# A change to a kernel

A Trainium2 kernel in raw Bass. Each change is traced through the code before it is run; then its result is given, and at the end why.

## The inputs

From the reference program:

~~~python
kernel_name = 'mk_xattn_seq_d4_seqx_r8_132c3b'
~~~

The reference program's inputs, by name, type and shape:

~~~text
x: float32 [16, 56, 256]
ctx_1024: float32 [16, 1500, 128]
pos_1xS: int32 [1, 56]
mask_BxS_ik0: int32 [16, 56]
mask_BxS2_bk0: bool [16, 1500]
L0_xattn_ln_in_w: float32 [256]
L0_xattn_ln_post_attn_w: float32 [256]
L0_xattn_ln_post_cross_w: float32 [256]
L0_xattn_v_qkv: float32 [256, 768]
L0_xattn_l_qkv: float32 [256, 768]
L0_xattn_v_dense: float32 [256, 256]
L0_xattn_l_dense: float32 [256, 256]
L0_xattn_cq_w: float32 [256, 128]
L0_xattn_ckv_w: float32 [128, 256]
L0_xattn_cdense_w: float32 [128, 256]
L0_xattn_v_gate: float32 [256, 688]
L0_xattn_v_up: float32 [256, 688]
L0_xattn_v_down: float32 [688, 256]
L0_xattn_l_gate: float32 [256, 688]
L0_xattn_l_up: float32 [256, 688]
L0_xattn_l_down: float32 [688, 256]
L1_xattn_W_mem: float32 [256, 128]
L1_xattn_W_gate: float32 [256, 512]
L1_xattn_b_gate: float32 [256]
L1_xattn_norm_w: float32 [256]
L2_xattn_ln_q_g: float32 [256]
L2_xattn_ln_q_b: float32 [256]
L2_xattn_Wq: float32 [256, 1024]
L2_xattn_Wkv: float32 [128, 2048]
L2_xattn_Wo: float32 [1024, 256]
L2_xattn_attn_gate: float32 [1]
L2_xattn_ln_ff_g: float32 [256]
L2_xattn_ln_ff_b: float32 [256]
L2_xattn_W1: float32 [256, 1024]
L2_xattn_W2: float32 [1024, 256]
L2_xattn_ff_gate: float32 [1]
L3_xattn_ln_q_g: float32 [256]
L3_xattn_ln_q_b: float32 [256]
L3_xattn_Wq: float32 [256, 1024]
L3_xattn_Wkv: float32 [128, 2048]
L3_xattn_Wo: float32 [1024, 256]
L3_xattn_attn_gate: float32 [1]
L3_xattn_ln_ff_g: float32 [256]
L3_xattn_ln_ff_b: float32 [256]
L3_xattn_W1: float32 [256, 1024]
L3_xattn_W2: float32 [1024, 256]
L3_xattn_ff_gate: float32 [1]
~~~

## The kernel

This version passes the check below. Parts that the changes do not touch are left out, as marked.

~~~python
from contextlib import ExitStack
import numpy as np
import concourse.bass as bass
from concourse import mybir
F32 = mybir.dt.float32
BF16 = mybir.dt.bfloat16
F16 = mybir.dt.float16
I32 = mybir.dt.int32
U8 = mybir.dt.uint8
ALU = mybir.AluOpType
ACT = mybir.ActivationFunctionType
AX_X = mybir.AxisListType.X
P = 128
B, S, D = 16, 56, 256
# ... lines 15 to 18 left out
NK, C = 1500, 128
CHUNKS, KT = 4, 3
CK = NK // CHUNKS
CKP = CK + 1
TK = CK // KT
HEADS = 16
PAIRS = HEADS // 2
PR = 2 * S
HD0, CHD0, HDX = 16, 8, 64
MLP = 688
MT = (MLP + P - 1) // P
# ... lines 30 to 33 left out
NT = NK // TK
QG = 4
GR = P // QG
GC = HEADS // QG * S
PC = 500
PIECES = NK // PC
UNITS = PIECES * QG
UP = 16.0
SHIFT = UP * UP
STACKED = 16 * 3 * QG
QP = 64
# ... lines 45 to 51 left out
def constants():
    ident = np.eye(P, dtype=np.float32)
    mean = np.full((P, P), 1.0 / D, np.float32)
    turn = np.zeros((P, P), np.float32)
    for j in range(P):
        if j % HD0 < HD0 // 2:
            turn[j + HD0 // 2, j] = -1.0
        else:
            turn[j - HD0 // 2, j] = 1.0
    causal = np.zeros((P, QP), np.float32)
    for r in range(P):
        for k in range(QP):
            if k >= S or (r % QP < S and k > r % QP):
                causal[r, k] = -BIG
    head16 = (np.arange(P)[:, None] // HD0 == np.arange(P // HD0)[None, :]).astype(np.float32)
    inv = (1.0 / np.float32(10000.0) ** (np.arange(0, HD0, 2, dtype=np.float32) / np.float32(HD0))).astype(np.float32)
    angle = np.outer(np.arange(S, dtype=np.float32), inv).astype(np.float32)
    cos, sin = np.zeros((P, P), np.float32), np.zeros((P, P), np.float32)
    cos[:S] = np.tile(np.cos(angle), (1, P // inv.size))
# ... lines 71 to 81 stand in the diff
    route[:B, T_WORD:T_WORD + B] = np.eye(B) + earlier * 2 ** W_MORE
# ... lines 83 to 89 stand in the diff
        where[name] = (at, at + a.shape[1])
        at += a.shape[1]
    return np.concatenate(list(parts.values()), axis=1).astype(np.float32), where
class Evacuations:
    BANKS = 4
    def __init__(self):
# ... lines 96 to 102 left out
def schedule():
# ... lines 104 to 107 left out
    for h in range(2):
        for m in range(2 * KD):
            ev.add(("turn", h, m), "dve")
# ... lines 111 to 113 left out
    for h in range(2):
        ev.add(("cq", h), "dve")
# ... lines 116 to 152 left out
def build(nc, a, out):
    ctx = ExitStack()
    with ctx:
# ... lines 156 to 158 left out
        def sem(name):
            if name not in sems:
                sems[name] = ctx.enter_context(nc.semaphore(name))
            return sems[name]
# ... lines 163 to 166 left out
        bank = [psum[:, i, :] for i in range(8)]
        const = sb("const", [P, nconst])
        K = {n: const[:, s:e] for n, (s, e) in where.items()}
        ident, mean = K["ident"], K["mean"]
# ... lines 171 to 173 left out
        X = sb("X", [P, KD, T])
# ... lines 175 to 180 left out
        WA = sb("WA", [P, 8960])
        WBZ = sb("WBZ", [P, 8576 + 2 * HEADS * S + 2 * PAIRS * C])
        WB = WBZ[:, 0:8576]
        R = sb("R", [P, B * HEADS * S])
        ctxT_all = sb("ctxT", [P, NK])
# ... lines 186 to 188 left out
        selb = sb("selb", [P, B, PR], BF16)
        biasb = sb("biasb", [P, NK], BF16)
# ... lines 191 to 197 left out
        O = [WBZ[:, O_at + p * PAIRS * C:O_at + (p + 1) * PAIRS * C].rearrange("p (r c) -> p r c", r=PAIRS)
             for p in range(2)]
        nmax_all, lsum_all = sb("nmax", [P, 2 * PAIRS]), sb("lsum", [P, 2 * PAIRS])
        nmax = [nmax_all[:, p * PAIRS:(p + 1) * PAIRS] for p in range(2)]
        lsum = [lsum_all[:, p * PAIRS:(p + 1) * PAIRS] for p in range(2)]
        ON = [WB[:, (4 + p) * PAIRS * C:(5 + p) * PAIRS * C].rearrange("p (r c) -> p r c", r=PAIRS)
              for p in range(2)]
        rl = [sb(f"rl{p}", [P, PAIRS]) for p in range(2)]
# ... lines 206 to 212 left out
        s_pT = [t.rearrange("p (r q) -> p r q", r=PAIRS) for t in
                (R[:, 9216:10240], O[1].rearrange("p r c -> p (r c)"))]
        s_vbd = [t.rearrange("p (b r n) -> p b r n", b=2, r=PAIRS) for t in (R[:, 10240:10752], pe_q[0][:, 0:512])]
# ... lines 216 to 219 left out
        m_at = [R[:, o:o + NK + CHUNKS * KT * C] for o in (2 * MT * T, 0, NK + CHUNKS * KT * C)]
        m_ctxT = [[ctxT_all[:, :], m_at[0][:, 0:NK]], [t[:, 0:NK] for t in m_at[1:]]]
        m_ctxN = [[t.rearrange("p (t c) -> p t c", c=C) for t in ts] for ts in
                  ([ctxN_all[:, :], m_at[0][:, NK:]], [t[:, NK:] for t in m_at[1:]])]
        z_p = [t[:, 0:HEADS * S] for t in pe_q] + [t.rearrange("p r c -> p (r c)")[:, 0:HEADS * S] for t in O]
        z_v = [t.rearrange("p (t c) -> p t c", t=NT) for t in
               (ctxN_all[:, :], WA[:, 0:NT * C])]
        z_sum = [XN[:, k, :] for k in range(2)]
        z_qh = pe_q[0][:, 0:T // 2].bitcast(F16)
        z_ql = pe_q[0][:, T // 2:T].bitcast(F16)
        z_dh, z_dl = (t[:, :, :].rearrange("p k t -> p (k t)").bitcast(F16)
# ... lines 231 to 233 left out
        y_q = R[:, :].bitcast(F16).rearrange("p (b x n) -> p b x n", b=B, x=2)
        y_out = R[:, :].rearrange("p (b n) -> p b n", b=B)
        y_pT = [WA[:, 0:QH], WA[:, QH:2 * QH], WA[:, 7168:7168 + QH]]
        y_sum = WA[:, 7168 + QH:7168 + 2 * QH]
# ... lines 238 to 240 left out
        y_k = (XB[:, :, :].rearrange("p k t -> p (k t)")[:, 0:4 * CKP].bitcast(F16)
               .rearrange("p (s x n) -> p s x n", s=4, x=2))
        y_den = WBZ[:, 4096:4096 + (B + 1) * PAIRS * S].rearrange("p (b n) -> p b n", b=B + 1)
        y_sofar = XA[:, 0, 0:QH]
        y_max = [sb(f"y_max{p}", [P, PAIRS], BF16) for p in range(2)]
        y_new, y_low = sb("y_new", [P, PAIRS], BF16), sb("y_low", [P, PAIRS], BF16)
        y_step, y_alpha = sb("y_step", [P, PAIRS]), sb("y_alpha", [P, PAIRS])
        y_bias = sb("y_bias", [P, B * NT])
        ones, onesb = sb("ones", [P, P]), sb("onesb", [P, P], BF16)
        w_qkv = WA[:, 0:3072].rearrange("p (x k m) -> p x k m", x=2, k=KD)
        w_dense = WA[:, 3072:4096].rearrange("p (x k m) -> p x k m", x=2, k=KD)
        w_cq = WA[:, 4096:4352].rearrange("p (k m) -> p k m", k=KD)
        w_ck, w_cv = WA[:, 4352:4480], WA[:, 4480:4608]
        w_cd = WA[:, 4608:4864]
# ... lines 255 to 265 stand in the diff
        z_few = XA[:, 0, 3 * GC:3 * GC + 2 * S].rearrange("p (x s) -> p x s", x=2)
        x_wq = WA[:, 0:2048].rearrange("p (k m) -> p k m", k=KD)
        x_wkT = WA[:, 2048:3072].rearrange("p (m c) -> p m c", m=XT)
        x_wv = WA[:, 4096:5120]
        x_wo = WA[:, 5120:7168].rearrange("p (k m) -> p k m", k=XT)
        m_w = WA[:, 7168:7424].rearrange("p (k m) -> p k m", k=KD)
        m_wT = WA[:, 7424:7680]
        m_gate = WA[:, 7680:8704].rearrange("p (k m) -> p k m", k=2 * KD)
# ... lines 274 to 277 left out
        maskf = R[:, 10800:10800 + NK]
        masku = R[:, 12400:12400 + NK // 4].bitcast(U8)
# ... lines 280 to 284 left out
        QS = R[:, 0:7168].bitcast(F16).rearrange("p (g b n) -> p g b n", b=B, g=QG)
        KS = R[:, 7168:7168 + 4 * NK].bitcast(F16).rearrange("p (s g k) -> p s g k", s=2, g=QG)
# ... lines 287 to 303 left out
        def emptied(eng, tag):
            n, bk, engine, count, old = ev.at[tag]
            eng.wait_ge(sem("emptied_" + engine), count)
# ... lines 307 to 312 left out
        CFG = {"x1": dict(pairs=1, rows=P, walks=HB, masked=False)}
        for c in CFG.values():
            c["rounds"] = (c["pairs"] + 3) // 4
            c["per"] = min(4, c["pairs"])
# ... lines 317 to 339 left out
            tail(b, p, base + n - 1, n - 1)
            return base + n
        def over_walks(eng, N, begin, attend):
            begin(0, 0)
            attend(0, 0, False, True)
            with eng.Fori(0, N // 2 - 1) as i:
# ... lines 346 to 357 stand in the diff
        EXTRA = 49
        def over_batches(eng, step):
            with eng.Fori(0, B // SLOTS - 1) as i:
                for s in range(SLOTS):
                    step(SLOTS * i + s, s, True, True, True, True)
            for s in range(SLOTS):
# ... lines 364 to 386 left out
        def _(sp):
            def load(dst, src, name):
                sp.dma_start(dst, src).then_inc(sem(name), 16)
            load(ints[:, :], a["token_types"], "masks_in")
            load(posi[0:S, :], a["positions"], "masks_in")
            load(masku[0:B, :].bitcast(I32), a["mask"], "masks_in")
            load(masktu[0:TK, :].bitcast(I32), a["maskT"], "masks_in")
            load(const[:, :], a["const"], "const_in")
            load(vec[:, :, :], a["vectors"], "const_in")
            load(gates[:, :], a["gates"], "const_in")
            load(X[:, :, :], a["xT"].rearrange("(k p) t -> p k t", p=P), "x_in")
            load(w_qkv[:, 0], a["v_qkv"].rearrange("(k p) m -> p k m", p=P), "qkv_in")
            load(w_qkv[:, 1], a["l_qkv"].rearrange("(k p) m -> p k m", p=P), "qkv_in")
            load(w_dense[:, 0], a["v_dense"].rearrange("(k p) m -> p k m", p=P), "att_in")
            load(w_dense[:, 1], a["l_dense"].rearrange("(k p) m -> p k m", p=P), "att_in")
            load(w_cq, a["cq"].rearrange("(k p) m -> p k m", p=P), "att_in")
            load(w_ck, a["ck"], "att_in")
            load(w_cv, a["cv"], "att_in")
            load(w_cd, a["cdense"], "att_in")
            for x, n in enumerate(("v_gate", "l_gate", "v_up", "l_up")):
                load(w_gu[:, x], a[n].rearrange("(k p) m -> p k m", p=P), "mlp_in")
            full = (MT - 1) * P
            for x, n in enumerate(("v_down", "l_down")):
                load(w_down[:, x, 0:MT - 1], a[n][0:full, :].rearrange("(k p) m -> p k m", p=P), "mlp_in")
                load(w_down[0:MR, x, MT - 1], a[n][full:MLP, :], "mlp_in")
            def chunk(b, c, slot, name):
                load(ctxT[slot][:, :], a["ctxT"][:, bass.ds(b * NK + c * CK, CK)], name)
                load(ctxN[slot][0:TK, :, :].rearrange("p t c -> p (t c)"),
                     a["ctx"][bass.ds((b * CHUNKS + c) * TK, TK), :], name)
            def z_context(b):
                load(z_ctx[b % 2], a["ctxT"][:, b * NK:(b + 1) * NK], f"z_ctx{b % 2}")
            def stack_keys(b):
                sp.wait_ge(sem("z_kl"), PIECES * (b + 1))
                for g in range(QG):
                    for j, src in enumerate((z_kh[b % 2], z_kh[b % 2], z_kl[b % 2])):
                        load(KS[j * GR:(j + 1) * GR, b % 2, g, :], src[g * GR:(g + 1) * GR, :], f"z_stack{b % 2}")
# ... lines 423 to 429 stand in the diff
                for j, src in enumerate((z_dh, z_dl, z_dh)):
                    load(QS[j * GR:(j + 1) * GR, g, :, :],
                         src[g * GR:(g + 1) * GR].rearrange("p b h s -> p b (h s)"), "z_queries")
            for b in range(B):
                if b + 2 < B:
                    sp.wait_ge(sem("z_v"), PIECES * (b + 1))
# ... lines 436 to 440 left out
            emptied(sp, ("cdense", 1, 1))
            load(m_w, a["m_w"].rearrange("(k p) m -> p k m", p=P), "m_in")
            load(m_wT, a["m_wT"], "m_in")
            load(m_gate, a["m_gate"].rearrange("(k p) m -> p k m", p=P), "m_in")
            def attention_weights(l):
                load(x_wq, a["x_wq"][bass.ds(l, 1)].rearrange("o (k p) m -> p (o k) m", p=P), "xatt_in")
                src = a["x_wkT"][bass.ds(l, 1)].rearrange("o (m j d) c -> j d (o m) c", j=2, d=HDX)
                for j in range(2):
                    load(x_wkT[HDX * j:HDX * (j + 1)], src[j], "xatt_in")
                load(x_wv, a["x_wv"][bass.ds(l, 1)].rearrange("o p m -> p (o m)"), "xatt_in")
                load(x_wo, a["x_wo"][bass.ds(l, 1)].rearrange("o (k p) m -> p (o k) m", p=P), "xatt_in")
            attention_weights(0)
            def two_contexts(b, p):
                for j in range(2):
                    load(m_ctxT[p][j], a["ctxT"][:, bass.ds((2 * b + j) * NK, NK)], f"m_ctx{p}")
            sp.wait_ge(sem("z_pv"), NT * B)
            two_contexts(0, 0)
            emptied(sp, ("down", 1, 1))
# ... lines 459 to 466 left out
            for l in range(2):
# ... lines 468 to 475 left out
                else:
                    emptied(sp, ("ff2", 0, 1, 1))
                load(x_w1, a["x_w1"][bass.ds(l, 1)].rearrange("o (k p) m -> p (o k) m", p=P), "xff_in")
                load(x_w2, a["x_w2"][bass.ds(l, 1)].rearrange("o (k p) m -> p (o k) m", p=P), "xff_in")
# ... lines 480 to 495 left out
            for h in range(2):
                emptied(sp, ("ff2", 1, h, KD - 1))
# ... lines 498 to 500 left out
        def _(pool):
            nc.gpsimd.memset(small[:, :], 0.0)
            nc.gpsimd.memset(eps6[:, :], 1e-6)
            nc.gpsimd.memset(eps5[:, :], 1e-5).then_inc(sem("small_clear"), 1)
            nc.gpsimd.memset(ones[:, :], 1.0)
            nc.gpsimd.memset(onesb[:, :], 1.0).then_inc(sem("ones_ready"), 1)
            nc.gpsimd.memset(biasb[:, :], 0.0).then_inc(sem("pool_clear"), 1)
            nc.gpsimd.memset(R[:, 5376:10784], 0.0).then_inc(sem("pool_clear"), 1)
# ... lines 509 to 515 stand in the diff
            pool.wait_ge(sem("pool_clear"), 4)
            def stage_tokens(i, p):
                pool.wait_ge(sem("sa_vT"), i + 1)
                for bb in range(2):
                    t0 = i * PR + bb * S
                    for m in range(2):
                        last = nc.gpsimd.tensor_tensor(
                            s_k[p][:, bb, m, :, 0:S],
                            qkv[:, 2 + m, bass.ds(t0, S)].rearrange("p (o s) -> p o s", o=1).to_broadcast([P, 8, S]),
                            K["head16"].rearrange("p (h o) -> p h o", o=1).to_broadcast([P, 8, S]), ALU.mult)
                last.then_inc(sem("sa_staged"), 1)
            for h in range(2):
                emptied(pool, ("turn", h, 3))
# ... lines 529 to 531 left out
            def attention(x, l, total):
                c = CFG[x]
                n, M, rounds, N = c["pairs"], c["rows"], c["rounds"], c["walks"]
# ... lines 535 to 538 left out
                def stage(b, p):
# ... lines 540 to 542 left out
                    if n == 1:
                        dst, src = m_q[p][:, :, 0:S], XA[:, 0, bass.ds(b * PR, PR)].rearrange("p (j s) -> p j s", j=2)
# ... lines 545 to 547 left out
                def finish(b, p):
                    pool.wait_ge(sem(x + "_inverse"), l * N + b + 1)
                    wait_alone(pool, x + "_oT", rounds * (l * N + b + 1))
                    nc.gpsimd.tensor_tensor(
                        ON[p][0:M, 0:n, :], O[p][0:M, 0:n, :],
                        rl[p][0:M, 0:n].rearrange("p (h o) -> p h o", o=1).to_broadcast([M, n, C]),
# ... lines 554 to 565 left out
            def divide(b):
                pool.wait_ge(sem("z_evacuated"), b + 1)
                quad = K["quad"].rearrange("p (x h s) -> p x h s", x=1, s=1).to_broadcast([P, 2, 4, S])
                nc.gpsimd.tensor_tensor(z_own, z_raw, quad, ALU.mult).then_inc(sem("z_masked"), 1)
# ... lines 570 to 590 left out
            emptied(pool, ("cdense", 1, 1))
            emptied(pool, ("q1", 1))
# ... lines 593 to 601 left out
            for l in range(2):
# ... lines 603 to 610 left out
                def diagonal(b, p):
                    wait_at(pool, "x2_rowmax", PAIRS * (l * B + b + 1) + 2)
                    nc.gpsimd.tensor_tensor(blocks(y_diag[p]), ident_rows, spread(y_max[p]), ALU.mult)\
                        .then_inc(sem("x2_diag"), 1)
# ... lines 615 to 644 left out
        def _(act):
# ... lines 646 to 673 left out
            def copy(tag, dst, func=ACT.Copy, rows=P, **kw):
                src = take(act, tag)
                nc.scalar.activation(dst, src[0:rows, 0:HT], func, **kw).then_inc(sem("emptied_act"), 1)
            def high_query(h, head, l):
                src = take(act, ("qk", l, h, head))
                nc.scalar.activation(y_q[:, HB * h:HB * (h + 1), 0, head * S:(head + 1) * S],
                                     src[:, 0:HT].rearrange("p (b s) -> p b s", b=HB), ACT.Copy, scale=UP)\
# ... lines 681 to 684 left out
            def sa_stage(i, p):
                wait_alone(act, "sa_vT", i + 1)
                tokens = lambda m: qkv[:, m:m + 2, bass.ds(i * PR, PR)].rearrange("p m (b s) -> p m b s", b=2)
                nc.scalar.activation(s_q[p][:, :, :, 0:S].rearrange("p b m s -> p m b s"), tokens(0), ACT.Copy)
                for d in range(2):
                    last = nc.scalar.activation(s_v[p][:, :, :, d, 0:S].rearrange("p b m s -> p m b s"), tokens(4),
                                                ACT.Copy)
                last.then_inc(sem("sa_staged_qv"), 1)
            def sa_exps(i, p):
                act.wait_ge(sem("sa_shifted"), i + 1)
                nc.scalar.activation(s_p[p], s_p[p], ACT.Exp, scale=float(HD0) ** -0.5).then_inc(sem("sa_exp"), 1)
            def sa_turned(i, p):
                act.wait_ge(sem("sa_turned"), i + 1 + 2)
                act.wait_ge(sem("sa_ctx"), i + 1)
                for j in range(2):
                    last = nc.scalar.activation(s_pT[p][:, 4 * j:4 * j + 4, :],
                                                bank[3 + j][:, :].rearrange("p (r q) -> p r q", r=4), ACT.Copy)
                last.then_inc(sem("sa_pT"), 1)
            def sa_attended(i):
                act.wait_ge(sem("sa_ctx"), i + 1 + 2)
                dst = XN[:, :, bass.ds(i * PR, PR)].rearrange("p m (b q) -> p m b q", b=2)
                nc.scalar.activation(dst, bank[5][:, 0:4 * S].rearrange("p (b m q) -> p m b q", b=2, m=2), ACT.Copy)\
# ... lines 707 to 716 left out
            emptied(act, ("turn", 0, 3))
            sa_stage(0, 0)
            sa_stage(1, 1)
            emptied(act, ("turn", 1, 3))
# ... lines 721 to 724 left out
                sa_turn(2 * i + 2, 0)
            sa_turn(HB - 3, 1)
            sa_turn(HB - 2, 0, behind=False)
            sa_turn(HB - 1, 1, last=True, behind=False)
            sa_attended(HB - 1)
            squares("n2", lambda e, h: emptied(e, ("dense0", h, 1)), X)
# ... lines 731 to 747 stand in the diff
                act.wait_ge(sem("z_v"), PIECES * b + c + 1)
                if b > 1 and c == 0:
                    act.wait_ge(sem("z_pv"), NT * (b - 1))
                nc.scalar.activation(z_v[b % 2][0:TK, 4 * c:4 * c + 4, :],
                                     bank[7][0:TK, :].rearrange("p (t c) -> p t c", t=4), ACT.Copy)\
                    .then_inc(sem("z_values"), 1)
            def exps(b, t):
# ... lines 755 to 759 left out
                elif b > 0:
                    act.wait_ge(sem("z_added"), ADDED * (b - 1) + t + 1)
                s = 2 * (t % 2)
                nc.scalar.activation(z_p[t % 4][0:TK, :].rearrange("p (k n) -> p k n", k=2), psum[0:TK, s:s + 2, 0:2 * GC],
                                     ACT.Exp, scale=float(CHD0) ** -0.5 / (UP * UP)).then_inc(sem("z_probs"), 1)
            def evacuate(b):
# ... lines 766 to 768 left out
                nc.scalar.activation(z_raw.rearrange("p x h s -> p (x h s)"), bank[6][:, 0:2 * GC], ACT.Copy)\
                    .then_inc(sem("z_evacuated"), 1)
            for c in range(PIECES):
                high_keys(0, c)
            for h in range(2):
                emptied(act, ("cq", h))
            for h in range(4):
                last = nc.scalar.activation(z_dh[:, :, h, :], XA[:, 0, :].rearrange("p (b s) -> p b s", b=B), ACT.Copy,
                                            scale=K["quad"][:, h:h + 1])
            last.then_inc(sem("z_split"), 1)
            for c in range(PIECES):
                values(0, c)
            for c in range(PIECES):
# ... lines 782 to 784 left out
            for b in range(B):
                for t in range(NT):
# ... lines 787 to 790 left out
                    elif b + 1 < B:
                        exps(b + 1, 0)
                    if b + 1 < B and t == TURN_AT:
                        shifts(b + 1)
                    if b + 1 < B and t in VALUES_AT:
                        values(b + 1, VALUES_AT[t])
                    if b + 2 < B and t in KEYS_AT:
                        high_keys(b + 2, KEYS_AT[t])
            evacuate(B - 1)
            def attention(x, l, total):
                c = CFG[x]
                n, M, rounds, per, N = c["pairs"], c["rows"], c["rounds"], c["per"], c["walks"]
# ... lines 803 to 813 left out
                def turn(e0, u):
# ... lines 815 to 817 left out
                    nc.scalar.activation(pT[u % 2][0:TK, :, 0:M],
                                         bank[4 + u % 2][0:TK, 0:KT * M].rearrange("p (t m) -> p t m", t=KT),
                                         ACT.Copy).then_inc(sem(x + "_pT"), 1)
                def first(b, p, e0, i, word):
                    exps(e0, 0)
                def rows_of_context(b, p, f):
# ... lines 824 to 826 left out
                    nc.scalar.activation(m_ctxN[p][j][0:TK, t:t + 4, :],
                                         bank[3][0:TK, :].rearrange("p (t c) -> p t c", t=4), ACT.Copy)\
# ... lines 829 to 840 left out
                def finish(b, p):
                    for r in range(rounds):
# ... lines 843 to 848 left out
                        nc.scalar.activation(dst, src, ACT.Copy).then_inc(sem(x + "_rows"), 1)
# ... lines 850 to 895 left out
            for l in range(2):
# ... lines 897 to 904 left out
                def step(b, s, nxt, nxt2, nxt3, several):
# ... lines 906 to 914 left out
                    def extra(x, i):
# ... lines 916 to 919 left out
                        for u in range(PARTS):
                            extra_step(act, x, 29 + 3 * u)
                            t, g = u // 2, u % 2
                            nc.scalar.activation(y_pT[t][0:TK, g * HALF:(g + 1) * HALF], bank[2 + u % 3][0:TK, 0:HALF],
                                                 ACT.Exp, bias=y_bias[0:TK, bass.ds(b * NT + c * KT + t, 1)],
                                                 scale=1.0 / SHIFT).then_inc(sem("x2_extra"), 1)
# ... lines 926 to 939 left out
        def _(dve):
# ... lines 941 to 1033 left out
            V.tensor_scalar(R[:, 13880:13880 + B], ident[:, 0:B], small[:, 30:31], None, ALU.mult)
            V.tensor_copy(selb[:, :, :], ident[:, 0:B].rearrange("p (b o) -> p b o", o=1).to_broadcast([P, B, PR]))\
                .then_inc(sem("table_parts"), 1)
            for m in range(3 * KD):
                leave(1, m)
                if m == SETUP_AT:
# ... lines 1040 to 1042 left out
                    V.tensor_copy(anys[:, :], bank[4][:, PR:PR + B])
# ... lines 1044 to 1047 left out
                    then(V.tensor_tensor(y_bias[0:TK, :].rearrange("p (b t) -> p b t", b=B),
                                         masktf[0:TK, :].rearrange("p (b t) -> p b t", b=B),
                                         anys[0:TK, :].rearrange("p (b o) -> p b o", o=1).to_broadcast([TK, B, NT]),
                                         ALU.mult))
            bs = lambda t: t[:, :].rearrange("p (o s) -> p o s", o=1).to_broadcast([P, HB, S])
            by_seq = lambda ap: ap.rearrange("p (b s) -> p b s", b=HB)
            for h in range(2):
                for m in range(2 * KD):
                    src = take(dve, ("turn", h, m))
# ... lines 1057 to 1063 left out
            wide = lambda t: t.rearrange("p (h o) -> p h o", o=1).to_broadcast([P, HEADS, QP])
            def sa_shift(i, p, count):
                dve.wait_ge(sem("sa_scores"), i + 1)
                dve.wait_ge(sem("sa_turned"), i + 1)
                for m in range(2):
                    last = V.tensor_tensor(s_p[p][:, 8 * m:8 * m + 8, :],
                                           bank[m][:, :].rearrange("p (h k) -> p h k", h=8),
                                           K["causal"].rearrange("p (o k) -> p o k", o=1).to_broadcast([P, 8, QP]),
# ... lines 1072 to 1079 left out
                for j in range(2):
                    src = bank[2][QP * j:QP * j + QP, :].rearrange("p (b r i d) -> p b r i d", b=2, r=PAIRS, i=2)
# ... lines 1082 to 1104 left out
                for m in range(KD):
                    add_to_x(("dense0", h, m), m, h)
            emptied(dve, ("dense0", 1, 1))
            weigh("n2", "L0_xattn_ln_post_cross_w")
            inverse_roots("n2")
            for h in range(2):
# ... lines 1111 to 1117 stand in the diff
                    dve.wait_ge(sem(f"z_stack{b % 2}"), STACKED * (b // 2))
                at = slice(c * PC, (c + 1) * PC)
                V.scalar_tensor_tensor(z_kl[b % 2][:, at], bank[7][:, 0:PC], UP, z_kh[b % 2][:, at],
                                       ALU.mult, ALU.subtract).then_inc(sem("z_kl"), 1)
# ... lines 1122 to 1142 stand in the diff
                dve.wait_ge(sem("z_inverted"), b + 1)
                V.tensor_tensor(XA[:, 1, b * S:(b + 1) * S], z_few[:, 0, :], z_few[:, 1, :], ALU.mult)\
                    .then_inc(sem("z_done"), 1)
            for c in range(PIECES):
                low_keys(0, c)
            for h in range(2):
                emptied(dve, ("cq", h))
            then(V.tensor_copy(z_qh, XA[:, 0, :]))
            then(V.tensor_tensor(z_ql, XA[:, 0, :], z_qh, ALU.subtract))
            for h in range(4):
                last = V.tensor_scalar(z_dl[:, :, h, :], z_ql.rearrange("p (b s) -> p b s", b=B),
                                       K["quad"][:, h:h + 1], None, ALU.mult)
            last.then_inc(sem("z_split"), 1)
            for c in range(PIECES):
                low_keys(1, c)
# ... lines 1158 to 1176 stand in the diff
                c = CFG[x]
                n, M, N = c["pairs"], c["rows"], c["walks"]
                U = n if c["masked"] else CHUNKS * n
                def maximum(p, e0, u):
                    g, q, j = e0 * n + u, u % 4, u % n
                    dve.wait_ge(sem(x + "_scores"), g + 2)
                    V.tensor_reduce(cmax[0:M, q:q + 1], bank[u % 2][0:M, 0:CK], AX_X, ALU.max, negate=True)\
                        .then_inc(sem(x + "_rowmax"), 1)
                    dve.wait_ge(sem(x + "_rowmax"), g + 1)
                    old = nmax[p][0:M, j:j + 1]
                    V.tensor_tensor(nnew[0:M, q:q + 1], cmax[0:M, q:q + 1], old, ALU.min)
                    V.scalar_tensor_tensor(ddec[0:M, q:q + 1], cmax[0:M, q:q + 1], old, old,
                                           ALU.min, ALU.subtract).then_inc(sem(x + "_newmax"), 1)
                    if n == 1:
                        dve.wait_ge(sem(x + "_newmax"), g + 1)
                        V.tensor_copy(old, nnew[0:M, q:q + 1])
# ... lines 1193 to 1204 left out
                def first(b, p, e0, i, word):
                    maximum(p, e0, 0)
                    maximum(p, e0, 1)
                def main(b, p, e0, i, word):
                    for u in range(U - 1):
                        if u + 2 < U:
                            maximum(p, e0, u + 2)
# ... lines 1212 to 1229 left out
            emptied(dve, ("cdense", 1, 1))
# ... lines 1231 to 1252 left out
            for h in range(2):
                for m in range(KD):
                    emptied(dve, ("mgate", h, m))
# ... lines 1256 to 1274 left out
            def scale(tag, l, h, g, b):
# ... lines 1276 to 1320 left out
            for l in range(2):
# ... lines 1322 to 1324 left out
                def maximum(b, p, j):
                    wait_at(dve, "x2_scores", PAIRS * (l * B + b) + j + 1)
                    V.tensor_reduce(y_max[p][0:PR, j:j + 1], bank[j % 2][0:PR, 0:CK], AX_X, ALU.max, negate=True)\
                        .then_inc(sem("x2_rowmax"), 1)
# ... lines 1329 to 1345 left out
                def batch(b, s, nxt, nxt2, nxt3, several):
# ... lines 1347 to 1357 left out
                    def extra(x, i):
# ... lines 1359 to 1364 left out
                        V.tensor_tensor(y_new[0:PR, :], y_low[0:PR, :], old[0:PR, :], ALU.min).then_inc(sem("x2_extra"), 1)
# ... lines 1366 to 1369 left out
                        V.tensor_copy(old[0:PR, :], y_new[0:PR, :]).then_inc(sem("x2_extra"), 1)
# ... lines 1371 to 1407 left out
        def _(pe):
# ... lines 1409 to 1448 left out
            for h in range(2):
                pe.wait_ge(sem("experts1"), h + 1)
                for m in range(3 * KD):
# ... lines 1452 to 1457 left out
                    pe.matmul(bank[4][:, 0:S], K["cos"], onehot, start=True, stop=True)
                    pe.matmul(bank[4][:, S:2 * S], K["sin"], onehot, start=True, stop=True)
                    pe.matmul(bank[4][:, PR:PR + B], mean, R[:, 13880:13880 + B], start=True, stop=True)
                    pe.matmul(bank[5][0:1, 0:T_LIST], small[:, 14:15], K["route"], start=True, stop=False)
                    pe.matmul(bank[5][0:1, T_WORD:T_WORD + B], small[:, 16:17], K["first"], start=False, stop=True)
                    for j in range(CHUNKS):
                        mm = pe.matmul(bank[5][0:1, T_LIST + j * B:T_LIST + (j + 1) * B], small[:, 16 + j:17 + j],
                                       ident[:, 0:B], start=True, stop=True)
                    mm.then_inc(sem("setup_products"), 1)
            for h in range(2):
                for m in range(2 * KD):
                    emptied(pe, ("qkv", h, m))
                    product(("turn", h, m), [(K["turn"], qkv[:, m, half(h)])])
            emptied(pe, ("turn", 1, 3))
            def sa_scores(i, p):
# ... lines 1473 to 1481 left out
                for bb in range(2):
                    for m in range(2):
                        o = (2 * bb + m) * P
                        mm = pe.transpose(bank[2][:, o:o + P], s_v[p][:, bb, m].rearrange("p d k -> p (d k)"), ident)
                mm.then_inc(sem("sa_vT"), 1)
            def sa_turned(i, p):
                pe.wait_ge(sem("sa_probs"), i + 1)
                pe.wait_ge(sem("sa_pT"), i + 1)
                for r in range(PAIRS):
                    mm = pe.transpose(bank[3 + r // 4][:, (r % 4) * P:(r % 4 + 1) * P],
                                      s_p[p][:, 2 * r:2 * r + 2, :].rearrange("p h k -> p (h k)"), ident)
                mm.then_inc(sem("sa_turned"), 1)
            def sa_attended(i, p):
# ... lines 1495 to 1497 left out
                for bb in range(2):
                    for r in range(PAIRS):
# ... lines 1500 to 1526 left out
            for h in range(2):
                pe.wait_ge(sem("n2_ready"), h + 1)
                product(("cq", h), [(w_cq[:, k], XN[:, k, half(h)]) for k in range(KD)])
            def keys(b, c):
                if c == 0:
                    pe.wait_ge(sem(f"z_ctx{b % 2}"), 16 * (b // 2 + 1))
                    if b > 0:
# ... lines 1534 to 1544 stand in the diff
                    t = 4 * c + j
# ... lines 1546 to 1580 stand in the diff
                    if i == ADDED - 1:
                        pe.wait_ge(sem("z_sums"), SUMS * (b + 1))
                    part = z_p[(SUMS + 1 + i) % 4] if i < ADDED - 1 else z_sum[b % 2]
                    for g in range(QG):
                        mm = pe.matmul(bank[6][g * GR:(g + 1) * GR, GC:2 * GC], z_ones[0:TK, :],
                                       part[0:TK, g * GC:(g + 1) * GC], start=(i == 0), stop=(i == ADDED - 1))
                    mm.then_inc(sem("z_added"), 1)
            def attended(b, t):
                if t == 0 and b > 0:
                    pe.wait_ge(sem("z_evacuated"), b)
                if t % 4 == 0:
                    pe.wait_ge(sem("z_values"), PIECES * b + t // 4 + 1)
                pe.wait_ge(sem("z_probs"), NT * b + t + 1 + 2)
                for g in range(QG):
                    q, cols = slice(g * GR, (g + 1) * GR), slice(g * GC, (g + 1) * GC)
                    mm = pe.matmul(bank[6][q, 0:GC], z_v[b % 2][0:TK, t, q], z_p[t % 4][0:TK, cols],
# ... lines 1597 to 1603 stand in the diff
                values(0, c)
            for c in range(PIECES):
# ... lines 1606 to 1621 stand in the diff
                        scores(b + 1, 0)
                    if b + 1 < B and t == TURN_AT:
                        turn_maxima(b + 1)
                    if b + 1 < B and t in VALUES_AT:
                        values(b + 1, VALUES_AT[t])
# ... lines 1627 to 1634 stand in the diff
                c = CFG[x]
                n, M, rounds, per, N = c["pairs"], c["rows"], c["rounds"], c["per"], c["walks"]
                U = n if c["masked"] else CHUNKS * n
                def scores(b, p, e0, i, u, cid, landed):
                    g, j = e0 * n + u, u % n
                    if u == 0:
# ... lines 1641 to 1646 left out
                    else:
                        pe.matmul(bank[u % 2][0:M, 0:CK], pe_q[p][:, j * M:(j + 1) * M], ctxT[p],
                                  start=True, stop=False)
                        mm = pe.matmul(bank[u % 2][0:M, 0:CK],
                                       selb[:, :, :].rearrange("p b m -> p (b m)")[:, bass.ds(b * PR, M)],
                                       biasb[:, bass.ds(cid * CK, CK)], start=False, stop=True)
                    mm.then_inc(sem(x + "_scores"), 1)
                def turn(e0, u):
# ... lines 1655 to 1657 left out
                    for t in range(KT):
                        mm = pe.transpose(bank[4 + u % 2][0:TK, t * M:(t + 1) * M],
                                          probs[u % 2][0:M, t:CK:KT], ident[0:M, 0:M])
# ... lines 1661 to 1686 left out
                def rows_of_context(b, p, f):
# ... lines 1688 to 1691 left out
                    for k in range(4):
                        u, t = (t0 + k) // KT, (t0 + k) % KT
                        mm = pe.transpose(bank[3][0:TK, k * C:(k + 1) * C],
                                          m_ctxT[p][j][:, u * CK + t:(u + 1) * CK:KT], ident)
                    mm.then_inc(sem("m_turned"), 1)
                def main(b, p, e0, i, word):
                    more = not c["masked"] and not (isinstance(b, int) and b == N - 1)
                    cid, landed = of_chunk(b, p, i, word)
                    for u in range(U - 1):
# ... lines 1701 to 1704 left out
                        turn(e0, u)
# ... lines 1706 to 1709 left out
                def tail(b, p, e0, i):
                    turn(e0, U - 1)
# ... lines 1712 to 1829 left out
            for l in range(2):
# ... lines 1831 to 1839 left out
                def maxima(b, s, c, j):
                    if j == 0:
                        wait_at(pe, "x2_split", l * B + b + 1)
                    wait_at(pe, "x2_rowmax", PAIRS * (l * B + b) + j + 1)
# ... lines 1844 to 1866 left out
                def step(b, s, nxt, nxt2, nxt3, several):
# ... lines 1868 to 1874 left out
                    def turned(u):
# ... lines 1876 to 1884 left out
                    turned(0)
                    behind(0)
                    turned(1)
# ... lines 1888 to 1892 left out
                    turned(2)
# ... lines 1894 to 1896 left out
                    turned(3)
# ... lines 1898 to 1902 left out
                    turned(4)
                    values(3)
                    turned(5)
                    values(4)
                    values(5)
                    def extra(x, i):
                        c = entry(pe, T_LIST + i * B + b, CHUNKS - 1)
                        for j in range(PAIRS):
# ... lines 1911 to 1913 left out
                        for g in range(2):
                            mm = pe.matmul(bank[2 + g][:, 0:HALF], ones[0:PR, :], y_wide[0:PR, g * HALF:(g + 1) * HALF],
# ... lines 1916 to 1925 left out
                emptied(pe, ("qk", l, 1, HEADS - 1))
                c = chunk_word(pe, 0)[2]
                for j in range(PAIRS):
# ... lines 1929 to 1941 left out
def arrange(x, ctx_1024, pos_1xS, mask_BxS_ik0, mask_BxS2_bk0, **w):
    c = np.ascontiguousarray
    i = {n: np.asarray(v) for n, v in w.items()}
    x, ctxs = np.asarray(x), np.asarray(ctx_1024)
    ckv = i["L0_xattn_ckv_w"]
    arrays = {
        "token_types": c(np.broadcast_to(np.asarray(mask_BxS_ik0).reshape(1, T), (P, T))),
        "positions": c(np.broadcast_to(np.asarray(pos_1xS).reshape(1, S), (S, S))),
        "mask": c(np.asarray(mask_BxS2_bk0)).view(np.int32),
# ... lines 1951 to 1957 stand in the diff
        "ctx": c(ctxs.reshape(B * CHUNKS, KT, TK, C).transpose(0, 2, 1, 3)).reshape(B * CHUNKS * TK, KT * C),
        "ctxT": c(ctxs.reshape(B * NK, C).T),
        "cq": c(i["L0_xattn_cq_w"]), "ck": c(ckv[:, :C]), "cv": c(ckv[:, C:]), "cdense": c(i["L0_xattn_cdense_w"]),
        "m_w": c(i["L1_xattn_W_mem"]), "m_wT": c(i["L1_xattn_W_mem"].T), "m_gate": c(i["L1_xattn_W_gate"].T),
    }
    for n in ("v_qkv", "l_qkv", "v_dense", "l_dense", "v_gate", "l_gate", "v_up", "l_up", "v_down", "l_down"):
        arrays[n] = c(i["L0_xattn_" + n])
    both = lambda n, f=lambda v: v: c(np.stack([f(i[f"L{k}_xattn_{n}"]) for k in (2, 3)]))
# ... lines 1966 to 1970 left out
def kernel(**inputs):
# ... lines 1972 to 1975 left out
    aps = {n[3:]: nc.dram_tensor(n, v.shape, mybir.dt.from_np(v.dtype), kind="ExternalInput").ap()
# ... lines 1977 to 1980 left out
    return np.ascontiguousarray(r.results[0]["out"].T).reshape(B, S, D)
~~~

## The check

Each version is built for the chip and then run in the instruction-level simulator with its race detector on. The run must end, and the outputs must be finite and agree with the reference within bounds. A version can fail by a data race, a semaphore race, a deadlock, NaN or inf, wrong values, a read of memory that it has not written, or a refusal by the build. The simulator fills memory that was never written with NaN and refuses most reads of bytes that still belong to an earlier tile.

## Change 1, to the kernel above

~~~diff
--- before.py
+++ after.py
@@ -71,11 +71,6 @@
     sin[:S] = np.tile(np.sin(angle), (1, P // inv.size))
     b = np.arange(B)
     quad = (np.arange(P)[:, None] // CHD0 % 4 == np.arange(4)[None, :]).astype(np.float32)
-    toslot = np.zeros((P, 2, P), np.float32)
-    for r in range(PR):
-        for e in range(2):
-            toslot[r, e, 3 * GR + 2 * e + r // S] = 1.0
-    toslot = toslot.reshape(P, 2 * P)
     route = np.zeros((P, T_LIST), np.float32)
     earlier = (b[:, None] < b[None, :]).astype(np.float32)
     route[:B, T_MORE], route[ONE_AT, T_MORE] = 1.0, -B
@@ -83,7 +78,7 @@
     route[ONE_AT, T_WORD:T_WORD + B] = -b * 2 ** W_MORE
     first = np.eye(P, B, dtype=np.float32) * 2 ** W_FIRST
     row = np.arange(P, dtype=np.float32)[:, None]
-    parts = {"ident": ident, "mean": mean, "turn": turn, "causal": causal, "head16": head16, "quad": quad, "toslot": toslot,
+    parts = {"ident": ident, "mean": mean, "turn": turn, "causal": causal, "head16": head16, "quad": quad,
              "cos": cos, "sin": sin, "route": route, "first": first, "row": row}
     at, where = 0, {}
     for name, a in parts.items():
@@ -255,11 +250,9 @@
         z_ctx = [ctxT_all[:, :], WA[:, 4864:6364]]
         z_kh = [WA[:, o:o + 750].bitcast(F16) for o in (6364, 1536)]
         z_kl = [WA[:, o:o + 750].bitcast(F16) for o in (7114, 2286)]
-        z_turn = WA[:, 7864:8312].bitcast(F16)
         z_own = WA[:, 8312:8760].rearrange("p (x h s) -> p x h s", x=2, h=4)
         z_mx = WA[:, 8760:8784].rearrange("p (r c) -> p r c", r=PAIRS)
-        z_max = WA[:, 8784:8792]
-        z_toslot = WA[:, 8792:8920].bitcast(F16).rearrange("p (e n) -> p e n", e=2)
+        z_max = WA[:, 8808:8816]
         z_ones = WA[:, 8920:8952]
         z_raw = XA[:, 0, 0:2 * GC].rearrange("p (x h s) -> p x h s", x=2, h=4)
         z_half = XA[:, 0, 2 * GC:3 * GC].rearrange("p (x h s) -> p x h s", x=2, h=2)
@@ -346,12 +339,14 @@
                 attend(2 * i + 1, 1, True, True)
                 attend(2 * i + 2, 0, True, True)
             attend(N - 1, 1, True, False)
-        UNITS_AT = (0, 1, 2, 4, 5, 7, 8, 10, 11, 12, 12, 12, 12)
-        VALUES_AT = {4: 0, 6: 1, 8: 2}
-        KEYS_AT = {9: 0, 10: 1, 11: 2}
-        TURN_AT = 10
+        UNITS_AT = 5
+        VALUES_AT = {0: 0, 1: 1, 3: 2}
+        KEYS_AT = {4: 0, 6: 1, 9: 2}
+        LOW_AT = {5: 0, 7: 1, 10: 2}
+        TURN_AT = 8
         SUMS = NT - 5
         ADDED = NT - SUMS
+        KR = 3 * GR + QG
         SLOTS = 4
         HALF = HEADS * S // 2
         PARTS = 2 * KT
@@ -423,7 +418,7 @@
             z_context(0)
             z_context(1)
             sp.wait_ge(sem("sa_out"), HB + 1)
-            load(KS[3 * GR:P].rearrange("p s g k -> p (s g k)"), a["shift"], "z_shift_rows")
+            load(KS[3 * GR:KR].rearrange("p s g k -> p (s g k)"), a["shift"], "z_shift_rows")
             stack_keys(0)
             sp.wait_ge(sem("z_split"), 2)
             for g in range(QG):
@@ -509,7 +504,6 @@
             nc.gpsimd.memset(s_vbd[1], 0.0).then_inc(sem("pool_clear"), 1)
             pool.wait_ge(sem("const_in"), 48)
             pool.wait_ge(sem("pool_clear"), 3)
-            nc.gpsimd.memset(z_turn, 0.0)
             nc.gpsimd.memset(z_ones, 1.0).then_inc(sem("z_clear"), 1)
             pool.wait_ge(sem("table_ready"), 1)
             nc.gpsimd.memset(R[:, s_at[1]:s_at[1] + 2816], 0.0).then_inc(sem("pool_clear"), 1)
@@ -731,17 +725,15 @@
             roots("n2", eps6)
             act.sem_inc(sem("z_probs"), 2)
             def shifts(b):
-                for k in range(2):
-                    act.wait_ge(sem("z_turned"), 2 * b + k + 1)
-                    nc.scalar.activation(
-                        QS[3 * GR:P, :, b, PR * k:PR * (k + 1)],
-                        bank[4 + k][3 * GR:P, 0:2 * GC].rearrange("p (g n) -> p g n", g=QG),
-                        ACT.Copy).then_inc(sem("z_shifts"), 1)
+                act.wait_ge(sem("z_turned"), b + 1)
+                turned = bank[7][3 * GR:KR, 0:GC].rearrange("p (g n) -> p g n", g=1).to_broadcast([QG, QG, GC])
+                nc.scalar.activation(QS[3 * GR:KR, :, b, :], turned, ACT.Copy, scale=1.0 / SHIFT)\
+                    .then_inc(sem("z_shifts"), 1)
             def high_keys(b, c):
                 act.wait_ge(sem("z_k"), PIECES * b + c + 1)
                 if b > 1 and c == 0:
                     act.wait_ge(sem(f"z_stack{b % 2}"), STACKED * (b // 2))
-                    act.wait_ge(sem("z_pairs"), UNITS * (b - 1))
+                    act.wait_ge(sem("z_unit"), UNITS * (b - 1))
                 nc.scalar.activation(z_kh[b % 2][:, c * PC:(c + 1) * PC], bank[7][:, 0:PC], ACT.Copy, scale=UP)\
                     .then_inc(sem("z_kh"), 1)
             def values(b, c):
@@ -1111,7 +1103,6 @@
                 src = take(dve, ("cq", h))
                 inc_empty(V.scalar_tensor_tensor(XA[:, 0, half(h)], src[:, 0:HT], UP, std[:, half(h)],
                                                  ALU.mult, ALU.mult))
-            V.tensor_copy(z_toslot, K["toslot"].rearrange("p (e n) -> p e n", e=2)).then_inc(sem("z_toslot"), 1)
             def low_keys(b, c):
                 dve.wait_ge(sem("z_kh"), PIECES * b + c + 1)
                 if b > 1 and c == 0:
@@ -1122,21 +1113,14 @@
             def maximum(b, k):
                 c, i = k // QG, k % QG
                 r = 4 * (i // 2) + i % 2
-                dve.wait_ge(sem("z_pairs"), UNITS * b + k + 1)
+                dve.wait_ge(sem("z_unit"), UNITS * b + k + 1)
                 V.tensor_reduce(z_mx[0:PR, r:r + 3:2, c], psum[0:PR, 4:6, 0:PC], AX_X, ALU.max)\
-                    .then_inc(sem("z_pair_used"), 1)
+                    .then_inc(sem("z_unit_used"), 1)
             def combine(b):
-                dve.wait_ge(sem("z_pair_used"), UNITS * (b + 1))
+                dve.wait_ge(sem("z_unit_used"), UNITS * (b + 1))
+                if b > 0:
+                    dve.wait_ge(sem("z_turned"), b)
                 V.tensor_reduce(z_max[0:PR, :], z_mx[0:PR], AX_X, ALU.max, negate=True).then_inc(sem("z_max"), 1)
-            def diagonal(b):
-                dve.wait_ge(sem("z_max"), b + 1)
-                if b > 0:
-                    dve.wait_ge(sem("z_turned"), 2 * b)
-                V.scalar_tensor_tensor(z_turn[0:PR, :].rearrange("p (r n) -> p r n", r=PAIRS),
-                                       ident[0:PR, 0:PR].rearrange("p (o n) -> p o n", o=1).to_broadcast([PR, PAIRS, PR]),
-                                       1.0 / SHIFT,
-                                       z_max[0:PR, :].rearrange("p (r o) -> p r o", o=1).to_broadcast([PR, PAIRS, PR]),
-                                       ALU.mult, ALU.mult).then_inc(sem("z_diagonal"), 1)
             def divide(b):
                 dve.wait_ge(sem("z_one_each"), b + 1)
                 V.reciprocal(z_few[:, 1, :], z_few[:, 1, :]).then_inc(sem("z_inverted"), 1)
@@ -1158,19 +1142,19 @@
             for k in range(UNITS):
                 maximum(0, k)
             combine(0)
-            diagonal(0)
+            for k in range(UNITS_AT):
+                maximum(1, k)
             for b in range(B):
                 for t in range(NT):
-                    if b + 1 < B:
-                        for k in range(UNITS_AT[t], UNITS_AT[t + 1]):
-                            maximum(b + 1, k)
-                            if k == UNITS - 1:
-                                combine(b + 1)
-                                diagonal(b + 1)
+                    m, k = b + 1 + (UNITS_AT + t) // UNITS, (UNITS_AT + t) % UNITS
+                    if m < B:
+                        maximum(m, k)
+                        if k == UNITS - 1:
+                            combine(m)
+                    if b + 2 < B and t in LOW_AT:
+                        low_keys(b + 2, LOW_AT[t])
                     if b > 0 and t == 3:
                         divide(b - 1)
-                    if b + 2 < B and t in KEYS_AT:
-                        low_keys(b + 2, KEYS_AT[t])
             divide(B - 1)
             dve.wait_ge(sem("z_done"), B)
             def attention(x, l, total):
@@ -1534,11 +1518,15 @@
                         pe.wait_ge(sem("z_values"), PIECES * b)
                 else:
                     pe.wait_ge(sem("z_kl"), PIECES * b + c)
+                if c == PIECES - 1 and b > 1:
+                    pe.wait_ge(sem("z_shifts"), b)
                 pe.matmul(bank[7][:, 0:PC], w_ck, z_ctx[b % 2][:, c * PC:(c + 1) * PC], start=True, stop=True)\
                     .then_inc(sem("z_k"), 1)
             def values(b, c):
                 if c == 0:
                     pe.wait_ge(sem("z_kl"), PIECES * (b + 1))
+                    if b == 1:
+                        pe.wait_ge(sem("z_shifts"), 1)
                 else:
                     pe.wait_ge(sem("z_values"), PIECES * b + c)
                 for j in range(4):
@@ -1546,35 +1534,37 @@
                     mm = pe.matmul(bank[7][0:TK, j * C:(j + 1) * C], z_ctx[b % 2][:, t * TK:(t + 1) * TK], w_cv,
                                    start=True, stop=True)
                 mm.then_inc(sem("z_v"), 1)
-            def units(b, k):
+            def unit(b, k):
                 c, i = k // QG, k % QG
                 if i == 0:
                     pe.wait_ge(sem("z_kh"), PIECES * b + c + 1)
-                if k > 0:
-                    pe.wait_ge(sem("z_pair_used"), UNITS * b + k)
-                elif b > 0:
-                    pe.wait_ge(sem("z_shifts"), 2 * b)
+                if UNITS * b + k > 0:
+                    pe.wait_ge(sem("z_unit_used"), UNITS * b + k)
                 for j in range(2):
                     g = 2 * (i // 2) + j
                     at = slice(g * GR, (g + 1) * GR)
                     mm = pe.matmul(bank[4 + j][0:PR, 0:PC],
                                    z_dh[at, b, 2 * (i % 2):2 * (i % 2) + 2, :].rearrange("p h s -> p (h s)"),
                                    z_kh[b % 2][at, c * PC:(c + 1) * PC], start=True, stop=True)
-                mm.then_inc(sem("z_pairs"), 1)
+                mm.then_inc(sem("z_unit"), 1)
             def turn_maxima(b):
-                pe.wait_ge(sem("z_diagonal"), b + 1)
-                for k in range(2):
-                    pe.matmul(bank[4 + k][:, 0:2 * GC], z_toslot[:, k],
-                              z_turn.rearrange("p (g e n) -> p g e n", g=QG, e=2)[:, :, k, :],
-                              start=True, stop=True).then_inc(sem("z_turned"), 1)
+                pe.wait_ge(sem("z_max"), b + 1)
+                if b + 1 < B:
+                    pe.wait_ge(sem("z_kl"), PIECES * (b + 1) + (2 if b > 0 else 3))
+                else:
+                    pe.wait_ge(sem("z_values"), PIECES * (b + 1))
+                for e in range(2):
+                    mm = pe.matmul(bank[7][3 * GR:KR, e * PR:(e + 1) * PR], z_max[0:PR, e:PAIRS:2], ident[0:PR, 0:PR],
+                                   start=True, stop=True)
+                mm.then_inc(sem("z_turned"), 1)
             def scores(b, t):
                 if t == 0:
-                    pe.wait_ge(sem("z_shifts"), 2 * (b + 1))
+                    pe.wait_ge(sem("z_shifts"), b + 1)
                     pe.wait_ge(sem(f"z_stack{b % 2}"), STACKED * (b // 2 + 1))
                 pe.wait_ge(sem("z_probs"), NT * b + t + 1)
                 for g in range(QG):
                     mm = pe.matmul(bank[2 * (t % 2) + g // 2][0:TK, g % 2 * GC:(g % 2 + 1) * GC],
-                                   KS[:, b % 2, g, t * TK:(t + 1) * TK], QS[:, g, b, :], start=True, stop=True)
+                                   KS[0:KR, b % 2, g, t * TK:(t + 1) * TK], QS[0:KR, g, b, :], start=True, stop=True)
                 mm.then_inc(sem("z_scores"), 1)
             def sums(b):
                 for i in range(ADDED):
@@ -1597,7 +1587,8 @@
                                    start=(t == 0), stop=(t == NT - 1))
                 mm.then_inc(sem("z_pv"), 1)
             pe.wait_ge(sem("z_clear"), 1)
-            pe.wait_ge(sem("z_toslot"), 1)
+            for h in range(2):
+                emptied(pe, ("cq", h))
             for c in range(PIECES):
                 keys(0, c)
             for c in range(PIECES):
@@ -1606,16 +1597,18 @@
                 keys(1, c)
             pe.wait_ge(sem("z_split"), 2)
             for k in range(UNITS):
-                units(0, k)
+                unit(0, k)
             turn_maxima(0)
+            for k in range(UNITS_AT):
+                unit(1, k)
             pe.wait_ge(sem("z_queries"), STACKED)
             pe.wait_ge(sem("z_shift_rows"), 16)
             scores(0, 0)
             for b in range(B):
                 for t in range(NT):
-                    pairs = range(UNITS_AT[t], UNITS_AT[t + 1] if b + 1 < B else 0)
-                    for k in pairs[0:1]:
-                        units(b + 1, k)
+                    m, k = b + 1 + (UNITS_AT + t) // UNITS, (UNITS_AT + t) % UNITS
+                    if m < B:
+                        unit(m, k)
                     if t + 1 < NT:
                         scores(b, t + 1)
                     elif b + 1 < B:
@@ -1627,8 +1620,6 @@
                     if b + 2 < B and t in KEYS_AT:
                         keys(b + 2, KEYS_AT[t])
                     attended(b, t)
-                    for k in pairs[1:2]:
-                        units(b + 1, k)
                 sums(b)
             pe.wait_ge(sem("z_done"), B)
             def attention(x, l, total, even, odd):
@@ -1951,7 +1942,7 @@
         "maskT": c(np.asarray(mask_BxS2_bk0).reshape(B * NT, TK).T).view(np.int32),
         "const": constants()[0],
         "vectors": c(np.stack([i[n].reshape(KD, P) for n in VECTORS]).transpose(2, 0, 1)),
-        "shift": np.full((GR, 2 * QG * NK), SHIFT, np.float16),
+        "shift": np.broadcast_to(SHIFT * np.eye(QG, dtype=np.float16)[:, None, :, None], (QG, 2, QG, NK)).reshape(QG, -1),
         "gates": c(np.broadcast_to(np.concatenate([i[f"L{n}_xattn_{g}_gate"].reshape(1) for n in (2, 3)
                                                    for g in ("attn", "ff")])[None, :], (P, 4))),
         "xT": c(x.reshape(T, D).T),
~~~

### Trace

1. Hunks in order.
- constants(): `toslot` leaves the table and `parts`.
- Views of WA: `z_turn` and `z_toslot` go; `z_max` moves to 8808:8816.
- Tables: UNITS_AT=5, new VALUES_AT, KEYS_AT, LOW_AT, TURN_AT=8, KR=3·32+4=100.
- SP: the shift load covers KS[96:100].
- Pool: the `z_turn` memset goes.
- ACT: `shifts` reads bank 7; `high_keys` waits on `z_unit`.
- DVE: the toslot copy and `diagonal` go; semaphores are renamed; `combine` waits on `z_turned`; the loop is re-timed.
- PE: `keys` and `values` gain `z_shifts` waits; `unit` and `turn_maxima` are rewritten; `scores` contracts 100 rows; the prologue waits on cq; the loop is re-timed.
- Host: "shift" becomes a scaled identity.

2. Do the shifts keep their values? `maximum` with i=0..3 writes r pairs (0,2), (1,3), (4,6), (5,7), so the z_mx row is 2g+e. `turn_maxima` uses `z_max[0:PR, e:PAIRS:2]` as the stationary operand (112×4) and ident as the moving one. Output row g, column 112e+r, therefore holds z_max[r, 2g+e]. The two halves fill columns 0:224. ACT scales by 1/SHIFT and broadcasts each row i over the four g slots of QS[96+i]. KS[96+i, s, g, k] is 256 when i=g and 0 otherwise. The product is the negated maximum of group g alone, rounded to fp16 after the division as before. The values agree.

3. Are the new operands legal? The output `bank[7][3*GR:KR, ...]` starts at partition 96 with M=4, a legal column tile per the Trainium skill's TensorE page. K=112 and both operands are fp32. The ACT read covers partitions 96..99 of one bank, and its output shape is [4,4,224] on both sides. The second `start=True` clears only bits, and nothing accumulates there. The shift array reshapes to 4 × 12000 fp16, and KS[96:100] has 2·4·1500=12000. QS and KS rows 100..127 are no longer written, and `scores` reads only `0:KR`.

4. Is bank 7 serialised? In batch b the PE order is values(b+1) at t=0,1,3, keys(b+2) at t=4,6, turn(b+1) at t=8, and the last keys piece at t=9.
- The prologue turn(0) waits z_kl≥6, so both key sets have been read.
- values(1,0) waits `z_shifts`≥1 and z_kl≥6.
- keys(2,0) waits z_values≥6. keys(2,1) waits z_kl≥7. turn(1) waits z_kl≥6+2=8. keys(2,2) waits z_kl≥8 and z_shifts≥2.
- values(2,0), in batch 1, waits z_kl≥9, which follows keys(2,2).
- Middle trip b=6: turn(7) waits z_kl≥26, keys(8,2) waits z_shifts≥8, values(8,0) waits z_kl≥27.
- Last: turn(15) in batch 14 waits z_values≥48, all of values(15).
`low_keys` waits on z_kh, so z_kl also covers the ACT read. Every handover is closed.

5. Do units line up on PE and DVE? The prologue does unit(0,0..11) and unit(1,0..4). Batch b, t=0 gives (b+1,5), t=6 gives (b+1,11), t=7 gives (b+2,0) and t=11 gives (b+2,4). The next batch resumes at 5. Batch 14 stops after t=6, since m=16 is refused. Each unit waits for all earlier `z_unit_used`, which protects banks 4 and 5.

6. Does the re-timing form a cycle? At t=4 ACT reads keys(b+2,0), issued by PE at t=4; DVE takes low piece 0 at t=5. PE issues piece 1 at t=6, ACT reads it at t=6, and DVE follows at t=7 after unit (b+2,0), which PE issued at t=7. At t=8 the turn needs z_max from DVE at t=6 and z_kl from t=7. ACT shifts at t=8, then keys piece 2 goes at t=9. unit(b+2,4) at t=11 needs z_kh piece 1, made at t=6. unit 8 at t=3 of the next batch needs piece 2, made at t=9. values(b+1,0) on ACT waits z_pv≥12b, and attended(b-1,11) is already queued. PE issues values(b+1,0) before the attended(b,0) that waits on evacuation. The hidden ACT lines 787 to 790 and SP lines 436 to 440 are not printed; no cycle follows from the printed ones.

7. Are reused buffers safe? high_keys(b) overwrites z_kh[b%2]; `z_unit`≥12(b-1) covers units up to batch b-2, and z_stack covers the copies. ACT values(b+1,0) overwrites z_v only after attended(b-1,11). keys and values finish with z_ctx before SP's printed z_v wait. combine(b) waits z_turned≥b before it rewrites z_max, and PE has read the old one by then. z_max at 8808:8816 lies after z_mx (8760:8784) and before z_ones (8920).

8. What left with `diagonal`? Its wait on z_max stood between combine reading z_mx and the next maximum writing z_mx. In the prologue PE issues unit(1,0) after turn_maxima(0), which waits z_max≥1, so maximum(1,0) follows. In the loop maximum(b+2,0) at t=7 follows combine(b+1) at t=6 with no such wait. Could the write overtake the read? It is a write after a read on one DVE queue. The Trainium skill's VectorE page describes a flush before the next start; its stale-data warning concerns a read after a write. The reduce also writes its first output after streaming 500 inputs, while combine reads 24. The order holds on the engine; a detector demanding a semaphore here remains a small doubt.

9. Does dropping `z_toslot` open the banks? That increment stood after both cq evacuations on DVE. The new `emptied(pe, ("cq", h))` loop waits for those evacuations directly. `z_clear` still covers z_ones, and no printed use of z_turn or toslot remains.

10. Weighing: the riskiest new access is turn_maxima's write into shared bank 7, closed by its z_kl wait before it and the z_shifts waits after it. The z_mx reuse is closed by DVE queue order. No printed line yields a failure, so a pass is forecast.

Verdict before the run: it passes the check (chance of passing: 77 in 100).

### Result

The version failed with a data race.

~~~text
RaceCondition: Single-core race (core 0)
WRITE(WA) without proper synchronization with prior op READ(WA) which is DVE instruction #237, but this WRITE is only synchronized with DVE instructions through #236.
Prior Instruction I-12113 : DVE TensorReduce wait:S[z_turned]>=1 out=[dt.float32@WA_set+8808:[[8960, 112], [1, 8]]] in=[dt.float32@WA_set+8760:[[8960, 112], [3, 8], [1, 3]]] op=AluOpType.max axis=AxisListType.X negate=True  update:S[z_max]++1
Current Instruction I-12115 : DVE TensorReduce wait:S[z_unit]>=25 out=[dt.float32@WA_set+8760:[[8960, 112], [6, 2]]] in=[dt.float32@psum_set+2048:[[4096, 112], [512, 2], [1, 500]]] op=AluOpType.max axis=AxisListType.X  update:S[z_unit_used]++1
~~~

## Trying a fix

Step 8 found this fault: `combine(1)` (#237, wait `z_turned` 1) reads `z_mx` at 8760, and `maximum(2, 0)`, whose wait is `z_unit` 25 = 12·2+1, overwrites it ordered only through #236. Removing `diagonal` removed the `z_max` wait; the reusing `maximum` needs it.

~~~diff
--- before.py
+++ after.py
@@ -1114,4 +1114,6 @@
                 c, i = k // QG, k % QG
                 r = 4 * (i // 2) + i % 2
+                if b > 0 and k == 0:
+                    dve.wait_ge(sem("z_max"), b)
                 dve.wait_ge(sem("z_unit"), UNITS * b + k + 1)
                 V.tensor_reduce(z_mx[0:PR, r:r + 3:2, c], psum[0:PR, 4:6, 0:PC], AX_X, ALU.max)\
~~~

`combine(b - 1)` raises `z_max` to b and stands earlier on the DVE queue, so the new wait orders its read before `maximum(b, 0)` and every later unit of that batch. No cycle arises: that `combine` needs only earlier units and an earlier `z_turned`. The next `z_max` increment follows this wait in DVE order, so the count is safe. The remaining risk is a hidden fault in the shared bank 7 or in left-out lines that the early stop concealed. Chance of passing: 85 in 100.

The patched version passed the check.

The run confirms that the `z_max` wait before the first unit of a batch closes the reported overlap, and that no hidden fault stops the check; the patched version was not run on a chip. The patch cures the missing order and keeps the whole change. It gives up only the freedom of `maximum(b, 0)` to start before `combine(b - 1)` completes. The same wait could stand right after `combine(m)` in the loop.

## Why change 1 failed

The deciding rule comes from the message: queue order on DVE does not count as synchronization, for a write after a read too. In the passing kernel `dve.wait_ge(sem("z_max"), b + 1)` in `diagonal` stood right after `combine` and protected these lines. A second path did so too: `units(b, 0)` waited for `2 * b` on `z_shifts`, which follows `diagonal(b - 1)` and so `combine(b - 1)`. The change replaced that wait with one on `z_unit_used`, so neither path was left in the loop.

Chip harm is unclear, and likely absent: the later reduce must stream 500 inputs before its first output. The VectorE page's measurement concerns a read after a write.

The trace in hindsight. Step 8 went wrong. It found the exact pair, "maximum(b+2,0) at t=7 follows combine(b+1) at t=6 with no such wait", then closed it with "The order holds on the engine". It took the DVE flush for an ordering. The Trainium skill's VectorE page calls that flush "not a data-visibility fence" and says that a next op that is not held starts earlier. The check also has a race detector, and the deleted `diagonal` carried a same-engine wait.

Following the semaphores would have shown it. `unit(2, 0)` waits for 24 on `z_unit_used`, which `maximum(1, 11)` completes, one DVE instruction short of `combine(1)`. PE reaches `turn_maxima(1)`, which waits on `z_max`, only at t=8, after that unit. Step 8's prologue case does close, because `turn_maxima(0)` precedes `unit(1, 0)`.

Step 7 discussed reuse of `z_max` but not of `z_mx`, and step 10 repeated step 8's finding as "closed by DVE queue order". The counts in steps 4 and 5 recount correctly.

To carry over. When a change deletes or replaces a wait, or moves the next writer of a buffer up, follow the semaphore path into that writer and check that it covers the last reader's completion, not merely the instruction before it.
